# A change to a kernel

A Trainium2 kernel in raw Bass. Each change is traced through the code before it is run; then its result is given, and at the end why.

## The inputs

The reference program's inputs, by name, type and shape:

~~~text
L0_attn_x: float32 [2, 1024, 128]
L0_attn_wq: float32 [1024, 128]
L0_attn_wk: float32 [1024, 128]
L0_attn_wv: float32 [1024, 128]
L0_attn_wo: float32 [128, 1024]
L0_ffn_router_w: float32 [128, 8]
L0_ffn_router_b: float32 [8]
L0_ffn_w1: float32 [8, 128, 256]
L0_ffn_b1: float32 [8, 256]
L0_ffn_w2: float32 [8, 256, 128]
L0_ffn_b2: float32 [8, 128]
L1_attn_qkv: float32 [384, 128]
L1_attn_wo: float32 [128, 128]
L1_ffn_fast_b: float32 [16, 16]
L1_ffn_w_fc: float32 [512, 128]
L1_ffn_w_proj: float32 [128, 512]
L1_ffn_u: float32 [512, 16]
L1_ffn_v: float32 [16, 128]
L1_ffn_gate: float32 []
~~~

## The kernel

This version passes the check below. Parts that the changes do not touch are left out, as marked.

~~~python
# ... lines 1 to 3 stand in the diff
from concourse import mybir
F32 = mybir.dt.float32
BF16 = mybir.dt.bfloat16
U32 = mybir.dt.uint32
ALU = mybir.AluOpType
ACT = mybir.ActivationFunctionType
AX = mybir.AxisListType
P = 128
B, S, D = 2, 1024, 128
T = B * S
NT = T // P
ST = S // P
BANK = 512
TPB = BANK // P
NB = T // BANK
HEADS = 16
# ... lines 20 to 22 left out
DH1 = D // HEADS
HPG = 4
G1 = HEADS // HPG
E, TOPK, F0 = 8, 2, 256
CAP = -(-T * TOPK * 5 // (E * 4))
FC0 = F0 // P
UNITS = FC0 * NB
F1 = 512
FC1 = F1 // P
# ... lines 32 to 40 stand in the diff
PARTS = 3
STACK = PARTS * PARTS * DH1
KIB = 1024
REGION = 160
C_IDENT, C_CAUSAL, C_UPPER, C_IOTA, C_END = 0, 128, 256, 384, 392
# ... lines 46 to 53 left out
def rotary_table():
    inv = (1.0 / np.float32(10000.0) ** (np.arange(0, DH1, 2, dtype=np.float32) / np.float32(DH1))).astype(np.float32)
    angle = np.arange(S, dtype=np.float32)[None, :] * inv[:, None]
# ... lines 57 to 68 stand in the diff
        self.rounds = []
        self.at_step = [[] for _ in range(self.n + 8)]
# ... lines 71 to 78 left out
        for step in range(self.n + 8):
            if 2 <= step < self.n + 2:
                c, b, qt, h = self.items[step - 2]
# ... lines 82 to 84 left out
            if project:
                c, at = divmod(step, self.per)
                for c2, b2, start in ((c, 1, 1), (c + 1, 0, self.per // B + 1)):
# ... lines 88 to 93 stand in the diff
    def add(self, step, what, args, engines):
        for e in engines:
# ... lines 96 to 101 stand in the diff
        return 0 <= i < self.n and self.items[i][3] == self.heads - 1
    def split_number(self, c, b, what, j):
        return ((c * B + b) - 1) * 4 + what * 2 + j
    def projected(self, c, b, what, j, engine):
        return next(n for w, args, n in self.rounds if w == "P" and args == (c, b, what, j))[engine]
    def projection(self, c, b, what, j):
        return next(r for r, (w, args, _) in enumerate(self.rounds) if w == "P" and args == (c, b, what, j))
# ... lines 109 to 119 left out
def build(nc, x, w0, wo0, router_w, router_b, w1, b1, w2, b2, wl1, wo1, fast_bT, w_fc, w_proj, uT, v, gate,
          consts, rotary, out):
    with ExitStack() as ctx:
        def sb(name, shape, dt=F32):
            return ctx.enter_context(nc.sbuf_tensor(name, shape, dt))
        def sem(name):
            return ctx.enter_context(nc.semaphore(name))
        region_at = -(-nc.sbuf_base // 64) * 64
        sb("region", [P, (REGION * KIB + region_at - nc.sbuf_base) // 4 + 8])
        def at(kib, name, shape, dt=F32):
            return nc.alloc_sbuf_tensor_at(name, shape, dt, offset=region_at + kib * KIB)
# ... lines 131 to 135 left out
        V0 = at(112, "V0", [P, B, ST, P])
        PT0 = at(120, "PT0", [P, 2, HPC, S])
# ... lines 138 to 144 stand in the diff
        lg, ex, top, before, wgt, sel0, sel1, keep = (router[:, n, :, :] for n in range(8))
        idx = at(52, "idx", [P, NT, 8], U32)
        selb = at(53, "selb", [P, NT, E], BF16)
        beforeb = at(54, "beforeb", [P, NT, E], BF16)
# ... lines 149 to 161 stand in the diff
        xn = at(148, "xn", [P, NT, D])
        relu = at(0, "relu", [P, FC1, T])
        X = sb("X", [P, NT, D])
        xnT = sb("xnT", [P, T])
# ... lines 166 to 176 left out
        ident = cst[:, C_IDENT:C_IDENT + P]
# ... lines 178 to 182 left out
        nmax = sb("nmax", [P, 4])
        scratch = sb("scratch", [1, 3])
# ... lines 185 to 191 stand in the diff
        rbs = sb("rbs", [1, E])
# ... lines 193 to 199 stand in the diff
        uTs = sb("uTs", [RANK, F1])
        vs = sb("vs", [RANK, D])
# ... lines 202 to 210 left out
        split = nc.dram_tensor("split", (2, PARTS, D, T), BF16, kind="Internal").ap()
        factors = nc.dram_tensor("factors", (CH0 * B, HPC, S), F32, kind="Internal").ap()
        pS = [ctx.enter_context(nc.psum_tensor(f"pS{i}", [P, 2 * BANK], F32)) for i in range(2)]
        pT = [ctx.enter_context(nc.psum_tensor(f"pT{i}", [P, BANK], F32)) for i in range(TBANKS)]
        pO = ctx.enter_context(nc.psum_tensor("pO", [P, BANK], F32))
        bank = [pS[0][:, 0:BANK], pS[0][:, BANK:2 * BANK], pS[1][:, 0:BANK], pS[1][:, BANK:2 * BANK],
                pT[0][:, :], pT[1][:, :], pT[2][:, :], pO[:, :]]
        ld_x, ld_c = sem("ld_x"), sem("ld_c")
        ld_w0, ld_w = sem("ld_w0"), sem("ld_w")
        ld_rot = sem("ld_rot")
        ld_half = [sem("ld_half0"), sem("ld_half1")]
        ld_w1 = [sem("ld_w1_0"), sem("ld_w1_1")]
        ld_w2 = [sem("ld_w2_0"), sem("ld_w2_1")]
# ... lines 224 to 228 left out
        yn_ready = [sem(f"yn_ready{k}") for k in range(5)]
        x_added = [sem(f"x_added{k}") for k in range(5)]
        xn_ready = [sem(f"xn_ready{k}") for k in range(5)]
        tr_done = [sem(f"tr_done{k}") for k in range(5)]
        xnT_ready = [sem(f"xnT_ready{k}") for k in range(5)]
        y_done = [sem(f"y_done{k}") for k in range(5)]
        dens_inverted, turned, turned_copied, factors_out, factors_in, rescaled = (sem(n) for n in ("dens_inverted", "turned", "turned_copied", "factors_out", "factors_in", "rescaled"))
        split_step, wide_ready, ld_wo1 = sem("split_step"), sem("wide_ready"), sem("ld_wo1")
        names = ["s", "mx", "z", "p", "t", "cp_act", "cp_dve", "rd1", "rd", "o", "rs", "n"]
# ... lines 238 to 246 stand in the diff
        rank_done = sem("rank_done")
# ... lines 248 to 254 stand in the diff
        w1e_done, w2e_done, we_ready = sem("w1e_done"), sem("w2e_done"), sem("we_ready")
# ... lines 256 to 261 stand in the diff
            for j in range(NB):
                sp.dma_start(X[:, j * TPB:(j + 1) * TPB, :],
                             x[j * BANK:(j + 1) * BANK, :].rearrange("(n p) d -> p n d", p=P)).then_inc(ld_x, 16)
# ... lines 265 to 305 left out
            for c in range(CH0):
# ... lines 307 to 309 left out
                if c + 1 < CH0:
                    sp.wait_ge(A[0]["t"], plan.projection(c, 1, 2, 1) + 1)
                    sp.dma_start(w0s[:, :, :], w0[c + 1, :, :, :]).then_inc(ld_w0, 16)
                spread(2 * c)
                if c + 1 < CH0:
# ... lines 315 to 351 stand in the diff
                             X[:, j * TPB:(j + 1) * TPB, :]).then_inc(stored, 16)
            sp.wait_ge(stored, 16 * NB)
        @block.gpsimd
        def _(pool):
            def powers(k):
                for what, j in stage_order(k):
                    if what == "y moments":
                        power_of(k, 0, j)
                    if what == "y norm":
                        t = slice(j * TPB, (j + 1) * TPB)
                        pool.wait_ge(yn_ready[k], j + 1)
                        pool.tensor_tensor(X[:, t, :], X[:, t, :], yn[:, j % 2, :, :], ALU.add).then_inc(x_added[k], 1)
                    if what == "x moments":
                        power_of(k, 1, j)
            def power_of(k, w, j):
                r = rstd[:, w, j * TPB:(j + 1) * TPB]
                pool.wait_ge(var[w][k], j + 1)
                pool.tensor_tensor(r, r, power[:, :], ALU.pow).then_inc(rst[w][k], 1)
# ... lines 370 to 411 left out
            for half in range(CH0 * B):
# ... lines 413 to 417 left out
                values = attnT[:, half % B, half // B, :]
                pool.wait_ge(A[0]["n"], (half + 1) * ST)
# ... lines 420 to 430 stand in the diff
        def _(act):
            def copies_T(k):
                for j in range(NB):
                    act.wait_ge(tr_done[k], j + 1)
                    nc.scalar.copy(xnT[:, j * BANK:(j + 1) * BANK], bank[4 + j]).then_inc(xnT_ready[k], 1)
            def projected(a, args, p):
# ... lines 437 to 446 left out
                elif what == 1:
                    nc.scalar.copy(Kh[0:DH0, b, 0, cols], p[0:DH0, :])
                    i = nc.scalar.copy(Kh[DH0:P, b, 1, cols], p[DH0:P, :])
# ... lines 450 to 455 stand in the diff
            def attention(k):
                a, plan = A[k], L[k]
                PT = PT0 if k == 0 else PT1
                def rounds_out(i):
                    for r in plan.at_step[i]:
                        what, args, copies = plan.rounds[r]
                        if "act" not in copies:
                            continue
# ... lines 464 to 469 stand in the diff
                        if g >= 2:
                            act.wait_ge(a["o"], g - 1)
                        nc.scalar.copy(PT[:, g % 2, h, k0 * P:(k0 + nk) * P], pT[r % TBANKS][:, 0:nk * P])\
                            .then_inc(a["cp_act"], 1)
                def exponential(i):
                    if i < plan.n:
                        _, b, qt, h = plan.items[i]
# ... lines 477 to 490 left out
                        nc.scalar.activation(probs[:, i % NPROB, 0:n], src[:, 0:n], ACT.Exp,
                                             bias=nmax[:, i % 4:i % 4 + 1], scale=-1.0,
                                             accum_out=total).then_inc(a["p"], 1)
                for i in range(plan.n + QUEUED + 1):
# ... lines 495 to 497 left out
                        exponential(i)
                        rounds_out(i)
# ... lines 500 to 505 stand in the diff
                projected(A[0], L[0].rounds[r][1], pT[r % TBANKS][:, :])
            attention(0)
            act.wait_ge(lowA_done, 1)
            nc.scalar.activation(lowA[:, :], bank[4][0:RANK, 0:D], ACT.Copy, scale=gates[:, 0:1]).then_inc(lowA_ready, 1)
            act.wait_ge(w1e_done, 1)
            nc.scalar.copy(w1e[:, :], bank[5]).then_inc(we_ready, 1)
            act.wait_ge(w2e_done, 1)
            nc.scalar.copy(w2e[:, :, :], bank[6]).then_inc(we_ready, 1)
# ... lines 514 to 568 stand in the diff
                nc.scalar.copy(xnT[:, j * BANK:(j + 1) * BANK], bank[4 + j % 2]).then_inc(xnT_ready[3], 1)
                for f in range(FC1 + 1):
                    if f < FC1:
                        u = j * FC1 + f
                        act.wait_ge(fc_done, u + 1)
                        nc.scalar.activation(relu[:, f, j * BANK:(j + 1) * BANK], bank[6 + f % 2], ACT.Relu).then_inc(relu_ready, 1)
# ... lines 575 to 579 left out
        def _(dve):
            def moments(k, w, j, tile):
                for n in range(j * TPB, (j + 1) * TPB):
                    i = nc.vector.bn_stats(stats[:, w, n, :], tile(n))
                i.then_inc(st[w][k], 1)
                dve.wait_ge(st[w][k], 2 * j + 1)
                for n in range(j * TPB, (j + 1) * TPB):
                    i = nc.vector.bn_aggr(mv[:, w, n, :], stats[:, w, n, :])
                i.then_inc(st[w][k], 1)
                dve.wait_ge(st[w][k], 2 * j + 2)
                nc.vector.tensor_scalar_add(rstd[:, w, j * TPB:(j + 1) * TPB], mv[:, w, j * TPB:(j + 1) * TPB, 1], EPS)\
                    .then_inc(var[w][k], 1)
            def norm(k, w, j, tile, to, done):
                dve.wait_ge(rst[w][k], j + 1)
                for n in range(j * TPB, (j + 1) * TPB):
                    i = nc.vector.tensor_scalar(to(n), tile(n), mv[:, w, n, 0:1], rstd[:, w, n:n + 1],
                                                ALU.subtract, ALU.mult)
                i.then_inc(done, 1)
            def norm_stage(k, y, y_ready):
                for what, j in stage_order(k):
                    if what == "y moments":
                        y_ready(j)
                        moments(k, 0, j, y)
                    if what == "y norm":
                        if j >= 2:
                            dve.wait_ge(x_added[k], j - 1)
                        norm(k, 0, j, y, lambda n: yn[:, j % 2, n % TPB, :], yn_ready[k])
                    if what == "x moments":
                        if k > 0:
                            dve.wait_ge(x_added[k], j + 1)
                        else:
                            dve.wait_ge(ld_x, 16 * (j + 1))
                        moments(k, 1, j, lambda n: X[:, n, :])
                    if what == "x norm":
                        norm(k, 1, j, lambda n: X[:, n, :], lambda n: xn[:, n, :], xn_ready[k])
# ... lines 615 to 628 left out
            def copy_turned(half):
                dve.wait_ge(turned, half + 1)
# ... lines 631 to 636 stand in the diff
                def outputs(g):
# ... lines 638 to 683 left out
                for i in range(plan.n + QUEUED + 2):
# ... lines 685 to 694 left out
                    if i < plan.n:
# ... lines 696 to 701 stand in the diff
                            continue
# ... lines 703 to 728 left out
            nc.vector.tensor_scalar(half_down[:, :], wsc[:, :], -0.5, None, ALU.mult).then_inc(q_d, 1)
# ... lines 730 to 732 left out
                return lambda j: dve.wait_ge(y_done[k], j + 1)
# ... lines 734 to 741 stand in the diff
            dve.wait_ge(r_, 1)
            nc.vector.tensor_tensor(lg, logits,
                                    m1[:, :].rearrange("p (n o) -> p n o", o=1).to_broadcast([P, NT, E]),
                                    ALU.subtract).then_inc(r_, 1)
# ... lines 746 to 781 left out
            nc.vector.tensor_tensor(wgt, wgt, keep, ALU.mult).then_inc(wgt_ready, 1)
            dve.wait_ge(wgt_ready, 1)
            for j in range(NB):
# ... lines 785 to 830 stand in the diff
            norm_stage(4, y_tile, y_ready(4))
        @block.tensor
        def _(pe):
# ... lines 834 to 840 left out
            def project(args, p):
                _, b, what, j = args
# ... lines 843 to 845 left out
                for t in range(TPB):
# ... lines 847 to 852 stand in the diff
                if half >= 1:
                    pe.wait_ge(turned_copied, half)
# ... lines 855 to 881 left out
            def attention(k):
                a, plan = A[k], L[k]
                def scores(i):
# ... lines 885 to 888 left out
                    if k == 0 and i % (plan.per // B) == 0:
                        if i == 0:
                            for e2 in ("act", "dve"):
                                pe.wait_ge(a["cp_" + e2], plan.projected(c, b, 1, 1, e2))
# ... lines 893 to 900 stand in the diff
                        if c0 >= c1:
                            continue
                        last = c1 == qt + 1
                        if k == 0:
# ... lines 905 to 914 stand in the diff
                    else:
                        nc.tensor.matmul(pS[i % 2][:, (off + qt) * P:(off + qt + 1) * P], identb[:, :], causalb[:, :],
                                         start=False, stop=True).then_inc(a["s"], 1)
                for i in range(plan.n + QUEUED + 1):
# ... lines 919 to 925 left out
                    if i < plan.n + 2:
                        if i >= 2:
                            pe.wait_ge(a["p"], i - 1)
                        for r in plan.at_step[i]:
                            what, args, copies = plan.rounds[r]
# ... lines 931 to 933 left out
                            if what == "P":
# ... lines 935 to 940 stand in the diff
                                    m = nc.tensor.transpose(pT[r % TBANKS][:, kt * P:(kt + 1) * P],
# ... lines 942 to 981 left out
            pe.wait_ge(xnT_ready[1], NB)
            for n in range(NT):
                nc.tensor.matmul(bank[4][:, n * E:(n + 1) * E], xnT[:, n * P:(n + 1) * P], rws[:, :],
# ... lines 985 to 1012 stand in the diff
            pe.wait_ge(wgt_ready, 1)
# ... lines 1014 to 1017 left out
            for n in range(NT):
                if n % TPB == 0:
                    pe.wait_ge(wgT_ready, n // TPB + 1)
                m = nc.tensor.matmul(bank[4 + n // TPB][:, (n % TPB) * P:(n % TPB + 1) * P], wgT[:, n * P:(n + 1) * P],
# ... lines 1022 to 1059 stand in the diff
            pe.wait_ge(ld_wo1, 16)
            for n in range(NT):
# ... lines 1062 to 1113 left out
    args = [nc.dram_tensor(f"in_{n}", a.shape, mybir.dt.from_np(a.dtype), kind="ExternalInput").ap() for n, a in arrays.items()]
# ... lines 1115 to 1118 left out
~~~

## The check

Each version is built for the chip and then run in the instruction-level simulator with its race detector on. The run must end, and the outputs must be finite and agree with the reference within bounds. A version can fail by a data race, a semaphore race, a deadlock, NaN or inf, wrong values, a read of memory that it has not written, or a refusal by the build. The simulator fills memory that was never written with NaN and refuses most reads of bytes that still belong to an earlier tile. The race detector takes semaphore waits and drains, with what follows from them, as order. Queue order serves between TensorE's matmuls and transposes, except in the row-tile case below; on another engine it does not order a compute instruction's write after an earlier compute instruction's read, whatever the distance. It also counts as data races, when nothing orders them, two engines on one PSUM bank and 32-partition quadrant, reads included; two matmuls from different row tiles of one tiling mode into one bank and quadrant; and two Pool instructions in which different Q7 cores both read or both write the same 16 partitions, the cores being counted from each operand's start partition. A wait on an engine's compute instruction covers its earlier compute instructions. Most reads of SBUF or PSUM bytes last written under another tensor's name are refused, padding included.

## Change 1, to the kernel above

~~~diff
--- before.py
+++ after.py
@@ -1,3 +1,4 @@
+import collections
 from contextlib import ExitStack
 import numpy as np
 import concourse.bass as bass
@@ -32,9 +33,9 @@
 RANK = 16
 NPROB = 3
 TBANKS = 3
-PROJ1 = (0, 1, 2, 3, 6, 7)
+PROJ1 = (6, 7, 2, 3)
 QUEUED = 4
-NMASK = 4
+NMASK = 3
 EPS = 1e-5
 MASKED = -1e30
 F32R = mybir.dt.float32r
@@ -57,12 +58,23 @@
     cos, sin = np.cos(angle), np.sin(angle)
     cos8, sin8 = np.concatenate([cos, cos]), np.concatenate([-sin, sin])
     return np.ascontiguousarray(np.stack([np.tile(cos8, (HEADS, 1)), np.tile(sin8, (HEADS, 1))], 1), np.float32)
+NORM_STEPS = {1: ("ym", 2), 2: ("ym", 3), 4: ("yn", 2), 5: ("yn", 3), 7: ("xm", 2), 8: ("xm", 3), 10: ("xn", 2), 11: ("xn", 3)}
+ROTATE_STEPS = {38: ("cos", 2), 39: ("cos", 3), 41: ("add", 2), 42: ("add", 3), 44: ("left", 2, 0), 47: ("left", 2, 1),
+                53: ("left", 3, 0), 57: ("left", 3, 1)}
+PART_STEPS = {43: (2, 0), 46: (2, 1), 51: (3, 0), 55: (3, 1)}
+SECOND_BATCH = collections.defaultdict(list)
+for _j in (2, 3):
+    SECOND_BATCH[11 + _j].append(("N", _j))
+    for _what in range(5):
+        SECOND_BATCH[16 + 2 * ((_j - 2) * 5 + _what)].append(("Q", (_j, _what)))
 class Attention:
     def __init__(self, heads, turns, copies, project):
         self.heads = heads
         tiles = list(range(ST)) if heads > 2 else [t + h * (ST // 2) for t in range(ST // 2) for h in range(2)]
         order = [(0, qt) for qt in tiles] + [(1, qt) for qt in reversed(tiles)]
         self.order = [(c, b, qt) for c in range(turns) for b, qt in order]
+        if heads > 2:
+            self.order = [(c, b, qt) for b in range(B) for c in range(turns) for qt in (tiles if c % 2 == 0 else reversed(tiles))]
         self.items = [(c, b, qt, h) for c, b, qt in self.order for h in range(heads)]
         self.n = len(self.items)
         self.per = self.n // turns
@@ -88,6 +100,9 @@
                     u, odd = divmod(at - start, 2)
                     if 0 <= u < 6 and not odd and c2 < turns:
                         self.project(step, c2, b2, u)
+            if not project:
+                for r, args in SECOND_BATCH[step]:
+                    self.add(step, r, args, ["act"])
             self.done_by.append(dict(self.copied))
     def project(self, step, c, b, u):
         self.add(step, "P", (c, b, u // 2, u % 2), ["act", "dve"] if (c, b) == (0, 0) and u // 2 < 2 else ["act"])
@@ -96,6 +111,10 @@
             self.copied[e] += 1
         self.at_step[step].append(len(self.rounds))
         self.rounds.append((what, args, {e: self.copied[e] for e in engines}))
+    def side(self, what, args):
+        return next(r for r, (w, a, _) in enumerate(self.rounds) if (w, a) == (what, args))
+    def side_copied(self, what, args):
+        return self.rounds[self.side(what, args)][2]["act"]
     def group(self, i):
         return i // self.heads
     def ends_group(self, i):
@@ -138,7 +157,7 @@
         raw = at(156, "raw", [P, 2, BANK])
         probs = at(136, "probs", [P, NPROB, S])
         yn = at(136, "yn", [P, 2, TPB, D])
-        hT = at(0, "hT", [P, 2, FC0, T])
+        hT = at(0, "hT", [P, 2, FC0, S])
         acc = at(32, "acc", [P, NT, D])
         wgT = at(40, "wgT", [E, T])
         router = at(48, "router", [P, 8, NT, E])
@@ -149,13 +168,17 @@
         attn1T = at(0, "attn1T", [P, B, G1, S])
         V1 = at(32, "V1", [P, NT, P])
         Zb = at(40, "Zb", [P, NMASK, S], BF16)
-        Sm = at(48, "Sm", [P, NMASK, S])
-        cs = at(56, "cs", [P, 2, S])
+        Sm = at(46, "Sm", [P, NMASK, S])
+        parts1 = at(58, "parts1", [P, PARTS, S], BF16)
         QS = at(64, "QS", [P, B, HPG, S], BF16)
         KS = at(80, "KS", [P, B, HPG, S], BF16)
-        rot = at(96, "rot", [P, 8, S])
+        rot = [at(96, "rot0", [P, 4, S]), at(16, "rot1", [P, 4, S])]
         PT1 = at(96, "PT1", [P, 2, HPG, S])
-        parts = at(136, "parts", [P, 2, PARTS, S], BF16)
+        parts0 = at(136, "parts0", [P, 2, PARTS, S], BF16)
+        yn2 = at(132, "yn2", [P, 2, TPB, D])
+        cos = at(148, "cos", [P, S])
+        sin = at(156, "sin", [P, S])
+        xn2 = at(152, "xn2", [P, ST, D])
         rdb = at(128, "rdb", [P, 2, P])
         rs = at(129, "rs", [P, 2, P])
         wo1s = at(130, "wo1s", [P, G1, D])
@@ -185,7 +208,6 @@
         m1 = sb("m1", [P, NT])
         idxf = sb("idxf", [P, NT, TOPK])
         gsum = sb("gsum", [P, NT])
-        wcol = sb("wcol", [P, 2, NT])
         w0s = sb("w0s", [P, 3, P])
         wo0s = sb("wo0s", [P, CH0, D])
         rws = sb("rws", [P, E])
@@ -193,7 +215,6 @@
         w1s = sb("w1s", [P, 2, F0])
         w2s = sb("w2s", [P, 2, FC0, D])
         b1s = sb("b1s", [P, E, FC0])
-        b1e = sb("b1e", [P, 2, FC0])
         b2s = sb("b2s", [E, D])
         wl1s = sb("wl1s", [P, 5, P])
         fbs = sb("fbs", [RANK, RANK])
@@ -238,9 +259,8 @@
         A = [{n: sem(f"a{k}_{n}") for n in names} for k in range(2)]
         proj1, proj1_copied = sem("proj1"), sem("proj1_copied")
         pO_cleared = sem("pO_cleared")
-        rope, rope_sin, part_a, part_v, part_stored = sem("rope"), sem("rope_sin"), sem("part_a"), sem("part_v"), [sem("part_stored0"), sem("part_stored1")]
+        rope_cos, rope_sin, rope_done, part_a, part_v, part_stored = sem("rope_cos"), sem("rope_sin"), sem("rope_done"), sem("part_a"), sem("part_v"), sem("part_stored")
         ld_stack = [sem("ld_stack0"), sem("ld_stack1")]
-        b1_ready = sem("b1_ready")
         lg_done = sem("lg_done")
         r_ = sem("router_step")
         ex_ready = sem("ex_ready")
@@ -248,7 +268,6 @@
         wgt_ready = sem("wgt_ready")
         wgT_done, wgT_ready = sem("wgT_done"), sem("wgT_ready")
         b2_done = sem("b2_done")
-        wcol_ready = sem("wcol_ready")
         up_done, h_ready, down_done, added = sem("up_done"), sem("h_ready"), sem("down_done"), sem("added")
         q_d, q_p = sem("scales_ready"), sem("quant_step")
         lowA_done, lowA_ready = sem("lowA_done"), sem("lowA_ready")
@@ -256,6 +275,15 @@
         fc_done, relu_ready, sq_ready = sem("fc_done"), sem("relu_ready"), sem("sq_ready")
         stored = sem("stored")
         L = [Attention(HPC, CH0, ["act", "dve"], True), Attention(HPG, G1, ["act"], False)]
+        per_batch = FC0 * S // BANK
+        def split_step_of(i, j):
+            return 2 * j + i + 1 if i < 2 else 2 * i + j + 1
+        def down_bank(m, j):
+            return 4 + j + (2 * (m % 2) if m < E else 0)
+        def part_of(i):
+            return parts0[:, i, :, :] if i < 2 else parts1[:, :, :]
+        def rotated(i, swapped):
+            return rot[i // 2][:, 2 * (i % 2) + swapped, :]
         block = ctx.enter_context(nc.Block())
         @block.sync
         def _(sp):
@@ -315,37 +343,46 @@
                     halves(c + 1, 0)
             spread(B * CH0 - 1)
             sp.wait_ge(y_done[1], NB)
-            sp.dma_start(cs[:, :, :], rotary).then_inc(ld_rot, 16)
             sp.dma_start(wo1s[:, :, :], wo1).then_inc(ld_wo1, 16)
-            with sp.Fori(0, E // 2 - 1) as t:
-                for e in range(2):
-                    sp.wait_ge(up_done, (t * 2 + e) * UNITS + UNITS)
-                    sp.dma_start(w1s[:, e, :], w1[bass.ds(t * 2 + 2 + e, 1), :, :].rearrange("o p f -> p (o f)")).then_inc(ld_w1[e], 16)
-                    sp.wait_ge(down_done, (t * 2 + e) * NB + NB)
-                    sp.dma_start(w2s[:, e, :, :], w2[bass.ds(t * 2 + 2 + e, 1), :, :].rearrange("o (c p) d -> p (o c) d", p=P)).then_inc(ld_w2[e], 16)
-            def stacks(b, g):
+            sp.wait_ge(tr_done[1], NB)
+            sp.dma_start(cos[:, :], rotary[:, 0, :]).then_inc(ld_rot, 16)
+            sp.dma_start(sin[:, :], rotary[:, 1, :]).then_inc(ld_rot, 16)
+            for m in range(2, B * E):
+                e = m % E
+                sp.wait_ge(up_done, (m - 1) * per_batch)
+                sp.dma_start(w1s[:, m % 2, :], w1[e, :, :]).then_inc(ld_w1[m % 2], 16)
+                sp.wait_ge(down_done, (m - 1) * (S // BANK))
+                sp.dma_start(w2s[:, m % 2, :, :], w2[e, :, :].rearrange("(c p) d -> p c d", p=P)).then_inc(ld_w2[m % 2], 16)
+            def stacks(half):
+                b, g = divmod(half, G1)
                 def heads(w, parts):
                     return split[w, parts, g * (HPG * DH1):(g + 1) * (HPG * DH1), b * S:(b + 1) * S]\
                         .rearrange("k (h d) s -> k d h s", h=HPG)
                 for i in range(PARTS):
                     for j in range(PARTS):
                         row = (i * PARTS + j) * DH1
-                        sp.dma_start(QS[row:row + DH1, b, :, :], heads(0, slice(i, i + 1)).rearrange("k d h s -> (k d) h s"))\
-                            .then_inc(ld_stack[b], 16)
-                        sp.dma_start(KS[row:row + DH1, b, :, :], heads(1, slice(j, j + 1)).rearrange("k d h s -> (k d) h s"))\
-                            .then_inc(ld_stack[b], 16)
-            for i in range(2):
-                sp.wait_ge(part_a, 2 * i + 2)
-                sp.wait_ge(part_v, 2 * i + 2)
-                sp.dma_start(split[i, :, :, 0:S].rearrange("k p s -> p k s"), parts[:, i, :, :]).then_inc(part_stored[i], 16)
-            for b in range(B):
-                for i in range(2):
-                    sp.wait_ge(part_stored[i], 16 * (b + 1))
-                stacks(b, 0)
-            for g in range(G1 - 1):
-                for b in range(B):
-                    sp.wait_ge(A[1]["s"], g * L[1].per + (b + 1) * L[1].per // B)
-                    stacks(b, g + 1)
+                        sp.dma_start(QS[row:row + DH1, half % 2, :, :], heads(0, slice(i, i + 1)).rearrange("k d h s -> (k d) h s"))\
+                            .then_inc(ld_stack[half % 2], 16)
+                        sp.dma_start(KS[row:row + DH1, half % 2, :, :], heads(1, slice(j, j + 1)).rearrange("k d h s -> (k d) h s"))\
+                            .then_inc(ld_stack[half % 2], 16)
+            def store(i):
+                sp.wait_ge(part_a, split_step_of(i, 1))
+                sp.wait_ge(part_v, split_step_of(i, 1))
+                b = i // 2
+                sp.dma_start(split[i % 2, :, :, b * S:(b + 1) * S].rearrange("k p s -> p k s"), part_of(i)).then_inc(part_stored, 16)
+            store(0)
+            store(1)
+            sp.wait_ge(part_stored, 32)
+            stacks(0)
+            stacks(1)
+            for half in range(2, G1 * B):
+                sp.wait_ge(A[1]["s"], (half - 1) * (L[1].per // B))
+                if half == G1:
+                    sp.wait_ge(part_stored, 64)
+                stacks(half)
+                if half == 2:
+                    store(2)
+                    store(3)
             for j in range(NB):
                 sp.wait_ge(x_added[4], j + 1)
                 sp.dma_start(out[j * BANK:(j + 1) * BANK, :].rearrange("(n p) d -> p n d", p=P),
@@ -420,11 +457,23 @@
                 pool.wait_ge(factors_in, 16 * HPC * (half + 1))
                 pool.tensor_tensor(values, values, rsb0, ALU.mult).then_inc(rescaled, 1)
             powers(1)
-            powers(2)
-            pool.wait_ge(ld_rot, 16)
-            for i in range(4):
-                pool.wait_ge(proj1_copied, 5 * (i // 2 * 2 + 1) + i % 2 * 2 + 2)
-                pool.tensor_tensor(rot[:, 2 * i + 1, :], rot[:, 2 * i + 1, :], cs[:, 1, :], ALU.mult).then_inc(rope_sin, 1)
+            for b in range(B):
+                banks = range(b * NB // B, (b + 1) * NB // B)
+                for j in banks:
+                    power_of(2, 0, j)
+                for j in banks:
+                    pool.wait_ge(yn_ready[2], j + 1)
+                    t = slice(j * TPB, (j + 1) * TPB)
+                    pool.tensor_tensor(X[:, t, :], X[:, t, :], yn2[:, j % 2, :, :], ALU.add).then_inc(x_added[2], 1)
+                for j in banks:
+                    power_of(2, 1, j)
+                pool.wait_ge(ld_rot, 32)
+                for i in (2 * b, 2 * b + 1):
+                    if b == 0:
+                        pool.wait_ge(proj1_copied, 5 + 2 * i + 2)
+                    else:
+                        pool.wait_ge(A[1]["cp_act"], L[1].side_copied("Q", (3, 2 * (i - 2) + 1)))
+                    pool.tensor_tensor(rotated(i, 1), rotated(i, 1), sin[:, :], ALU.mult).then_inc(rope_sin, 1)
             powers(3)
             powers(4)
         @block.scalar
@@ -450,6 +499,18 @@
                 else:
                     i = nc.scalar.copy(V0[:, b, j * TPB:(j + 1) * TPB, :], p)
                 i.then_inc(a["cp_act"], 1)
+            def projected1(j, what, p):
+                if what == 4:
+                    return nc.scalar.copy(V1[:, j * TPB:(j + 1) * TPB, :], p)
+                return nc.scalar.copy(rotated(j // 2 * 2 + what // 2, what % 2)[:, j % 2 * BANK:(j % 2 + 1) * BANK], p)
+            def part(i, j):
+                if i == 3 and j == 0:
+                    act.wait_ge(part_stored, 48)
+                if j == 0:
+                    act.wait_ge(rope_done, i + 1)
+                else:
+                    act.wait_ge(part_v, split_step_of(i, 0))
+                nc.scalar.copy(part_of(i)[:, j, :], rotated(i, 0)).then_inc(part_a, 1)
             def factors_out(a, g):
                 act.wait_ge(a["o"], g + 1)
                 nc.scalar.copy(rs[:, g % 2, :], pO[:, P:2 * P]).then_inc(a["rs"], 1)
@@ -464,6 +525,12 @@
                         act.wait_ge(a["t"], r + 1)
                         if what == "P":
                             projected(a, args, pT[r % TBANKS][:, :])
+                            continue
+                        if what == "N":
+                            nc.scalar.copy(xnT[:, args * BANK:(args + 1) * BANK], pT[r % TBANKS][:, :]).then_inc(a["cp_act"], 1)
+                            continue
+                        if what == "Q":
+                            projected1(*args, pT[r % TBANKS][:, :]).then_inc(a["cp_act"], 1)
                             continue
                         item, k0, nk = args
                         h, g = plan.items[item][3], plan.group(item)
@@ -500,6 +567,8 @@
                     else:
                         rounds_out(i)
                         exponential(i)
+                        if i in PART_STEPS:
+                            part(*PART_STEPS[i])
             copies_T(0)
             for r in range(L[0].ahead):
                 act.wait_ge(A[0]["t"], r + 1)
@@ -514,55 +583,32 @@
             copies_T(1)
             act.wait_ge(r_, 2)
             nc.scalar.activation(ex[:, :, :], lg[:, :, :], ACT.Exp).then_inc(ex_ready, 1)
-            def gelus(e, buf):
-                act.wait_ge(b1_ready, e + 1)
-                for u in range(UNITS):
+            def gelus(m):
+                for u in range(per_batch):
                     f, j = u % FC0, u // FC0
-                    act.wait_ge(up_done, e * UNITS + u + 1)
-                    nc.scalar.activation(hT[:, buf, f, j * BANK:(j + 1) * BANK], bank[u % 4], ACT.Gelu,
-                                         bias=b1e[:, buf, f:f + 1]).then_inc(h_ready, 1)
-            gelus(0, 0)
+                    act.wait_ge(up_done, m * per_batch + u + 1)
+                    nc.scalar.activation(hT[:, m % 2, f, j * BANK:(j + 1) * BANK], bank[u % 4 if m < E else u % 2], ACT.Gelu,
+                                         bias=b1s[:, m % E, f:f + 1]).then_inc(h_ready, 1)
+            act.wait_ge(ld_w, 16 * 12)
+            gelus(0)
             for j in range(NB):
                 act.wait_ge(wgT_done, j + 1)
                 nc.scalar.copy(wgT[:, j * BANK:(j + 1) * BANK], bank[4 + j][0:E, :]).then_inc(wgT_ready, 1)
-            with act.Fori(0, E // 2 - 1) as t:
-                gelus(t * 2 + 1, 1)
-                gelus(t * 2 + 2, 0)
-            gelus(E - 1, 1)
-            def part(i, j):
-                if j == 0 and i >= 2:
-                    act.wait_ge(part_stored[i % 2], 16)
-                if j == 0:
-                    act.wait_ge(rope, 2 * i + 2)
-                else:
-                    act.wait_ge(part_v, 2 * i + 1)
-                nc.scalar.copy(parts[:, i % 2, j, :], rot[:, 2 * i, :]).then_inc(part_a, 1)
-            for j in range(-1, NB):
-                if j < NB - 1:
-                    act.wait_ge(tr_done[2], j + 2)
-                    nc.scalar.copy(xnT[:, (j + 1) * BANK:(j + 2) * BANK], bank[4 + (j + 1) % 2]).then_inc(xnT_ready[2], 1)
-                if j < 0:
-                    continue
-                for what in range(5):
-                    u = j * 5 + what
-                    p = bank[PROJ1[u % len(PROJ1)]]
-                    act.wait_ge(proj1, u + 1)
-                    if what < 4:
-                        to = rot[:, (j // 2) * 4 + what, (j % 2) * BANK:(j % 2 + 1) * BANK]
-                    else:
-                        to = V1[:, j * TPB:(j + 1) * TPB, :]
-                    nc.scalar.copy(to, p).then_inc(proj1_copied, 1)
-                    if u in (10, 12, 14, 16):
-                        part((u - 10) // 4, (u - 10) // 2 % 2)
-            for i in range(2, 4):
-                part(i, 0)
-                part(i, 1)
-                act.wait_ge(part_v, 2 * i + 2)
-                act.wait_ge(part_a, 2 * i + 2)
-                act.dma_start(split[i % 2, :, :, S:2 * S].rearrange("k p s -> p k s"), parts[:, i % 2, :, :])\
-                    .then_inc(part_stored[i % 2], 16)
-            act.wait_ge(part_stored[0], 32)
-            act.wait_ge(part_stored[1], 32)
+            for m in range(1, B * E):
+                gelus(m)
+                if m == E + 3:
+                    for j in range(2):
+                        act.wait_ge(tr_done[2], j + 1)
+                        nc.scalar.copy(xnT[:, j * BANK:(j + 1) * BANK], bank[2 + j]).then_inc(xnT_ready[2], 1)
+                if m in (E + 3, E + 4):
+                    j = m - E - 3
+                    for what in range(5):
+                        u = j * 5 + what
+                        act.wait_ge(proj1, u + 1)
+                        projected1(j, what, bank[PROJ1[u % len(PROJ1)]]).then_inc(proj1_copied, 1)
+                if m in (E + 5, E + 6):
+                    part(0, m - E - 5)
+                    part(1, m - E - 5)
             attention(1)
             for j in range(NB):
                 act.wait_ge(tr_done[3], j + 1)
@@ -631,6 +677,40 @@
                 if half >= 1:
                     dve.wait_ge(factors_out, 16 * half)
                 nc.vector.tensor_copy(factorsT[:, :], pO[0:HPC * ST, P:2 * P]).then_inc(turned_copied, 1)
+            def second_norm(what, j):
+                def tile(n):
+                    return acc[:, n, :] if what[0] == "y" else X[:, n, :]
+                if what == "ym":
+                    last = j // 2 * E + E - 1
+                    dve.wait_ge(added, NT + last * ST + (j % 2 + 1) * TPB)
+                    moments(2, 0, j, tile)
+                elif what == "yn":
+                    if j >= 2:
+                        dve.wait_ge(x_added[2], j - 1)
+                    norm(2, 0, j, tile, lambda n: yn2[:, j % 2, n % TPB, :], yn_ready[2])
+                elif what == "xm":
+                    dve.wait_ge(x_added[2], j + 1)
+                    moments(2, 1, j, tile)
+                else:
+                    if j >= 2:
+                        dve.wait_ge(tr_done[2], 2)
+                    norm(2, 1, j, tile, lambda n: xn2[:, n % ST, :], xn_ready[2])
+            def rotate(what, i):
+                if what == "cos":
+                    dve.wait_ge(ld_rot, 32)
+                    if i < 2:
+                        dve.wait_ge(proj1_copied, 5 + 2 * i + 1)
+                    else:
+                        dve.wait_ge(A[1]["cp_act"], L[1].side_copied("Q", (3, 2 * (i - 2))))
+                    nc.vector.tensor_tensor(rotated(i, 0), rotated(i, 0), cos[:, :], ALU.mult).then_inc(rope_cos, 1)
+                else:
+                    dve.wait_ge(rope_cos, i + 1)
+                    dve.wait_ge(rope_sin, i + 1)
+                    nc.vector.tensor_tensor(rotated(i, 0), rotated(i, 0), rotated(i, 1), ALU.add).then_inc(rope_done, 1)
+            def left(i, j):
+                to = rotated(i, 0) if j == 0 else part_of(i)[:, 2, :]
+                dve.wait_ge(part_a, split_step_of(i, j))
+                nc.vector.tensor_tensor(to, rotated(i, 0), part_of(i)[:, j, :], ALU.subtract).then_inc(part_v, 1)
             def attention(k, put):
                 a, plan = A[k], L[k]
                 PT = PT0 if k == 0 else PT1
@@ -696,6 +776,14 @@
                         maximum(i)
                     if summed:
                         spread(plan.group(i - 2))
+                    if k == 1 and i in NORM_STEPS:
+                        second_norm(*NORM_STEPS[i])
+                    if k == 1 and i in ROTATE_STEPS:
+                        what, *rest = ROTATE_STEPS[i]
+                        if what == "left":
+                            left(*rest)
+                        else:
+                            rotate(what, *rest)
                     for r in plan.at_step[i]:
                         what, args, copies = plan.rounds[r]
                         if "dve" not in copies:
@@ -734,8 +822,6 @@
             dve.wait_ge(ld_half[0], CH0 * (16 * 6))
             dve.wait_ge(ld_half[1], CH0 * (16 * 6))
             norm_stage(1, y_tile, y_ready(1))
-            nc.vector.tensor_copy(b1e[:, 0, :], b1s[:, 0, :]).then_inc(b1_ready, 1)
-            nc.vector.tensor_copy(b1e[:, 1, :], b1s[:, 1, :]).then_inc(b1_ready, 1)
             dve.wait_ge(lg_done, 1)
             logits = bank[4][:, 0:NT * E].rearrange("p (n e) -> p n e", n=NT)
             nc.vector.tensor_reduce(m1[:, :], logits, AX.X, ALU.max).then_inc(r_, 1)
@@ -785,46 +871,36 @@
                 dve.wait_ge(b2_done, j + 1)
                 nc.vector.tensor_copy(acc[:, j * TPB:(j + 1) * TPB, :], bank[4 + j].rearrange("p (n d) -> p n d", n=TPB))\
                     .then_inc(added, TPB)
-            def weighted_sums(t, more):
-                dve.wait_ge(added, t * (2 * NT) + NT)
-                nc.vector.memset(scratch[:, 0:1], 0.0)
-                for e in range(2):
-                    nc.vector.tensor_copy(wcol[:, e, :], wgt[:, :, bass.ds(t * 2 + e, 1)].rearrange("p n o -> p (n o)"))\
-                        .then_inc(wcol_ready, 1)
-                for e in range(2):
-                    if more:
-                        dve.wait_ge(h_ready, (t * 2 + e) * UNITS + UNITS)
-                        nc.vector.memset(scratch[:, 1 + e:2 + e], 0.0)
-                        nc.vector.tensor_copy(b1e[:, e, :], b1s[:, bass.ds(t * 2 + 2 + e, 1), :].rearrange("p o f -> p (o f)"))\
-                            .then_inc(b1_ready, 1)
-                    dve.wait_ge(wcol_ready, t * 2 + 2)
-                    for n in range(NT):
-                        if n % TPB == 0:
-                            dve.wait_ge(down_done, (t * 2 + e) * NB + n // TPB + 1)
-                        nc.vector.scalar_tensor_tensor(acc[:, n, :], bank[4 + n // TPB][:, (n % TPB) * P:(n % TPB + 1) * P],
-                                                       wcol[:, e, n:n + 1], acc[:, n, :], ALU.mult, ALU.add).then_inc(added, 1)
-            with dve.Fori(0, E // 2 - 1) as t:
-                weighted_sums(t, True)
-            weighted_sums(E // 2 - 1, False)
-            norm_stage(2, lambda n: acc[:, n, :], lambda j: dve.wait_ge(added, E * NT + (j + 1) * TPB))
-            dve.wait_ge(ld_rot, 16)
-            def left(i, j):
-                to = rot[:, 2 * i, :] if j == 0 else parts[:, i % 2, 2, :]
-                dve.wait_ge(part_a, 2 * i + j + 1)
-                nc.vector.tensor_tensor(to, rot[:, 2 * i, :], parts[:, i % 2, j, :], ALU.subtract).then_inc(part_v, 1)
-            for i in range(5):
-                if i < 4:
-                    dve.wait_ge(proj1_copied, 5 * (i // 2 * 2 + 1) + i % 2 * 2 + 1)
-                    nc.vector.tensor_tensor(rot[:, 2 * i, :], rot[:, 2 * i, :], cs[:, 0, :], ALU.mult).then_inc(rope, 1)
-                if i >= 1:
-                    left(i - 1, 0)
-                if i < 4:
-                    dve.wait_ge(rope, 2 * i + 1)
-                    dve.wait_ge(rope_sin, i + 1)
-                    nc.vector.tensor_tensor(rot[:, 2 * i, :], rot[:, 2 * i, :], rot[:, 2 * i + 1, :], ALU.add).then_inc(rope, 1)
-                if i >= 1:
-                    left(i - 1, 1)
-            dve.wait_ge(proj1_copied, 20)
+            def sums(m, banks):
+                for j in banks:
+                    dve.wait_ge(down_done, m * 2 + j + 1)
+                    dve.wait_ge(added, NT + ((m - 1) * ST + (j + 1) * TPB if m % E else 0))
+                    for t in range(TPB):
+                        n = m // E * ST + j * TPB + t
+                        nc.vector.scalar_tensor_tensor(acc[:, n, :], bank[down_bank(m, j)][:, t * P:(t + 1) * P],
+                                                       wgt[:, n, m % E:m % E + 1], acc[:, n, :], ALU.mult, ALU.add).then_inc(added, 1)
+            for m in range(E):
+                sums(m, (0, 1))
+            for what in ("ym", "yn", "xm", "xn"):
+                second_norm(what, 0)
+                second_norm(what, 1)
+                if what != "xn":
+                    sums(E + "ym yn xm xn".split().index(what) // 2, ("ym yn xm xn".split().index(what) % 2,))
+            sums(E + 1, (1,))
+            sums(E + 2, (0, 1))
+            sums(E + 3, (0, 1))
+            rotate("cos", 0)
+            rotate("cos", 1)
+            sums(E + 4, (0, 1))
+            rotate("add", 0)
+            rotate("add", 1)
+            left(0, 0)
+            left(1, 0)
+            sums(E + 5, (0, 1))
+            left(0, 1)
+            left(1, 1)
+            sums(E + 6, (0, 1))
+            sums(E + 7, (0, 1))
             nc.vector.memset(pO[:, 0:P], 0.0).then_inc(pO_cleared, 1)
             attention(1, lambda g, b, qt: attn1T[:, b, g, qt * P:(qt + 1) * P])
             norm_stage(3, y_tile, y_ready(3))
@@ -847,6 +923,18 @@
                     col = b * S + j * BANK + t * P
                     m = nc.tensor.matmul(p[:, t * P:(t + 1) * P], xnT[:, col:col + P], w0s[:, 2, :],
                                          start=True, stop=True)
+                return m
+            def transpose1(j, p):
+                pe.wait_ge(xn_ready[2], j + 1)
+                for t in range(TPB):
+                    m = nc.tensor.transpose(p[:, t * P:(t + 1) * P], xn2[:, (j * TPB + t) % ST, :], ident)
+                return m
+            def project1(j, which, p):
+                if which < 4:
+                    return nc.tensor.matmul(p, wl1s[:, which, :], xnT[:, j * BANK:(j + 1) * BANK], start=True, stop=True)
+                for t in range(TPB):
+                    m = nc.tensor.matmul(p[:, t * P:(t + 1) * P], xnT[:, (j * TPB + t) * P:(j * TPB + t + 1) * P],
+                                         wl1s[:, 4, :], start=True, stop=True)
                 return m
             def turn(half):
                 pe.wait_ge(dens_inverted, half + 1)
@@ -893,8 +981,9 @@
                         else:
                             pe.wait_ge(split_step, 2 * HPC * (plan.split_number(c, b, 1, 1) + 1))
                         pe.wait_ge(ld_half[b], (c + 1) * (16 * 6))
+                    half = i // (plan.per // B)
                     if k == 1 and i % (plan.per // B) == 0:
-                        pe.wait_ge(ld_stack[b], (c + 1) * (16 * 2 * PARTS * PARTS))
+                        pe.wait_ge(ld_stack[half % 2], (half // 2 + 1) * (16 * 2 * PARTS * PARTS))
                     off = shift(k, qt) // P
                     split_at = TPB - off
                     for c0, c1 in ((0, min(qt + 1, split_at)), (split_at, qt + 1)):
@@ -905,10 +994,10 @@
                             c1 = max(c1, 2)
                             lhs, rhs = Qs[:, b, h, q], (Kh, Kl)
                         else:
-                            lhs, rhs = QS[0:STACK, b, h, q], (KS[0:STACK],)
+                            lhs, rhs = QS[0:STACK, half % 2, h, q], (KS[0:STACK],)
                         for n, keys in enumerate(rhs):
                             m = nc.tensor.matmul(pS[i % 2][:, (off + c0) * P:(off + c1) * P], lhs,
-                                                 keys[:, b, h, c0 * P:c1 * P], start=(n == 0),
+                                                 keys[:, b if k == 0 else half % 2, h, c0 * P:c1 * P], start=(n == 0),
                                                  stop=(n == len(rhs) - 1 and (k == 0 or not last)))
                     if k == 0:
                         m.then_inc(a["s"], 1)
@@ -935,6 +1024,12 @@
                                 if args[1:] == (0, 0, 0):
                                     pe.wait_ge(ld_w0, args[0] * 16 + 16)
                                 m = project(args, pT[r % TBANKS][:, :])
+                            elif what == "N":
+                                m = transpose1(args, pT[r % TBANKS][:, :])
+                            elif what == "Q":
+                                j, which = args
+                                pe.wait_ge(a["cp_act"], plan.side_copied("N", j))
+                                m = project1(j, which, pT[r % TBANKS][:, :])
                             else:
                                 item, k0, nk = args
                                 for kt in range(nk):
@@ -985,28 +1080,28 @@
                                  start=(n == 0), stop=False, skip_group_check=True)
             nc.tensor.matmul(bank[4][:, 0:NT * E], onesf[:, :], rbs[:, :].rearrange("o (n e) -> o n e", n=1).to_broadcast([1, NT, E]),
                              start=False, stop=True, skip_group_check=True).then_inc(lg_done, 1)
-            def up(e, buf, first=False):
-                pe.wait_ge(ld_w1[buf], (e - buf) * 8 + 16)
-                for u in range(UNITS):
-                    f, j = u % FC0, u // FC0
-                    if not first or u >= 4:
-                        pe.wait_ge(h_ready, e * UNITS + u - 3)
-                    nc.tensor.matmul(bank[u % 4], w1s[:, buf, f * P:(f + 1) * P], xnT[:, j * BANK:(j + 1) * BANK],
-                                     start=True, stop=True).then_inc(up_done, 1)
-            def down(e, buf):
-                pe.wait_ge(ld_w2[buf], (e - buf) * 8 + 16)
-                for n in range(NT):
-                    if n % TPB == 0:
-                        j = n // TPB
-                        pe.wait_ge(h_ready, e * UNITS + FC0 * (j + 1))
-                        pe.wait_ge(added, e * NT + (j + 1) * TPB)
-                    for f in range(FC0):
-                        m = nc.tensor.matmul(bank[4 + n // TPB][:, (n % TPB) * P:(n % TPB + 1) * P],
-                                             hT[:, buf, f, n * P:(n + 1) * P], w2s[:, buf, f, :],
-                                             start=(f == 0), stop=(f == FC0 - 1))
-                    if n % TPB == TPB - 1:
-                        m.then_inc(down_done, 1)
-            up(0, 0, first=True)
+            def up(m):
+                pe.wait_ge(ld_w1[m % 2], 16 * (m // 2 + 1))
+                for u in range(per_batch):
+                    f, j = u % FC0, m // E * 2 + u // FC0
+                    if m >= 1:
+                        pe.wait_ge(h_ready, m * per_batch + u - 1 if m > E or u >= 2 and m == E else m * per_batch + u - 3)
+                    nc.tensor.matmul(bank[u % 4 if m < E else u % 2], w1s[:, m % 2, f * P:(f + 1) * P],
+                                     xnT[:, j * BANK:(j + 1) * BANK], start=True, stop=True).then_inc(up_done, 1)
+            def down(m):
+                pe.wait_ge(ld_w2[m % 2], 16 * (m // 2 + 1))
+                for j in range(2):
+                    last = m - 2 if m <= E else m - 1
+                    pe.wait_ge(h_ready, m * per_batch + FC0 * (j + 1))
+                    pe.wait_ge(added, NT + (last * ST + (j + 1) * TPB if last >= 0 else 0))
+                    for t in range(TPB):
+                        for f in range(FC0):
+                            n = j * TPB + t
+                            i = nc.tensor.matmul(bank[down_bank(m, j)][:, t * P:(t + 1) * P],
+                                                 hT[:, m % 2, f, n * P:(n + 1) * P], w2s[:, m % 2, f, :],
+                                                 start=(f == 0), stop=(f == FC0 - 1))
+                    i.then_inc(down_done, 1)
+            up(0)
             pe.wait_ge(r_, 8 + NT)
             nc.tensor.matmul(bank[5][:, 0:NT * E], upperb[:, :], selb[:, :, :], start=True, stop=False)
             nc.tensor.matmul(bank[5][:, 0:NT * E], onesb[:, :], beforeb[:, :, :], start=False, stop=True).then_inc(rank_done, 1)
@@ -1022,38 +1117,24 @@
                                      b2s[:, :], start=True, stop=True)
                 if n % TPB == TPB - 1:
                     m.then_inc(b2_done, 1)
-            with pe.Fori(0, E // 2 - 1) as t:
-                for e in range(2):
-                    up(t * 2 + e + 1, 1 - e)
-                    down(t * 2 + e, e)
-            up(E - 1, 1)
-            down(E - 2, 0)
-            down(E - 1, 1)
-            pe.wait_ge(added, (E + 1) * NT)
-            for j in range(-1, NB):
-                if j < NB - 1:
-                    pe.wait_ge(xn_ready[2], j + 2)
-                    if j >= 1:
-                        pe.wait_ge(xnT_ready[2], j)
-                    for t in range(TPB):
-                        m = nc.tensor.transpose(bank[4 + (j + 1) % 2][:, t * P:(t + 1) * P], xn[:, (j + 1) * TPB + t, :], ident)
-                    m.then_inc(tr_done[2], 1)
-                if j < 0:
-                    continue
-                pe.wait_ge(xnT_ready[2], j + 1)
-                for what in range(5):
-                    u = j * 5 + what
-                    if u >= len(PROJ1):
-                        pe.wait_ge(proj1_copied, u - len(PROJ1) + 1)
-                    p = bank[PROJ1[u % len(PROJ1)]]
-                    if what < 4:
-                        m = nc.tensor.matmul(p, wl1s[:, what, :], xnT[:, j * BANK:(j + 1) * BANK], start=True, stop=True)
-                    else:
-                        for t in range(TPB):
-                            m = nc.tensor.matmul(p[:, t * P:(t + 1) * P], xnT[:, (j * TPB + t) * P:(j * TPB + t + 1) * P],
-                                                 wl1s[:, 4, :], start=True, stop=True)
-                    m.then_inc(proj1, 1)
-            pe.wait_ge(proj1_copied, 20)
+            for m in range(B * E):
+                if m + 1 < B * E:
+                    up(m + 1)
+                if m == E + 2:
+                    pe.wait_ge(h_ready, E * per_batch)
+                    for j in range(2):
+                        transpose1(j, bank[2 + j]).then_inc(tr_done[2], 1)
+                down(m)
+                if m in (E + 2, E + 3):
+                    j = m - E - 2
+                    pe.wait_ge(xnT_ready[2], 2)
+                    pe.wait_ge(added, NT + E * ST)
+                    for which in range(5):
+                        u = j * 5 + which
+                        if u >= len(PROJ1):
+                            pe.wait_ge(proj1_copied, u - len(PROJ1) + 1)
+                        project1(j, which, bank[PROJ1[u % len(PROJ1)]]).then_inc(proj1, 1)
+            pe.wait_ge(proj1_copied, 10)
             pe.wait_ge(pO_cleared, 1)
             attention(1)
             pe.wait_ge(A[1]["n"], len(L[1].order))
~~~

### Trace

1. Hunks in order.
- Constants: `PROJ1` becomes banks 6,7,2,3; `NMASK` becomes 3.
- Step tables and `Attention`: order by batch for heads > 2, plus "N" and "Q" rounds in L[1].
- Tensors: `hT` halved; `Sm`, `rot`, `parts0`, `parts1`, `cos`, `sin`, `yn2`, `xn2` placed; `wcol`, `b1e` dropped.
- Semaphores: `rope_cos`, `rope_done`, one `part_stored`.
- SP: weight loads unrolled over m=2..15, stacks by half, stores 0..3.
- Pool: stage 2 norm and sine products per batch.
- ACT: `gelus(m)`, bank 2/3 copies, `projected1`, `part`.
- DVE: `sums`, `second_norm`, `rotate`, `left`, steps inside attention.
- PE: `up(m)`, `down(m)`, `transpose1`, `project1`, half-indexed stacks.

2. Space map in KiB. `hT` 2·2·1024·4 B = 16: 0–16. `rot1` 16–32. `acc`/`V1` 32–40. `Zb` 6: 40–46. `Sm` 12: 46–58. `parts1` 6: 58–64. `QS` 64–80, `KS` 80–96, `rot0` 96–112, `PT1` 96–128, `rdb` 128, `rs` 129, `wo1s` 130–132, `yn2` 132–136, `parts0` and `probs` 136–148, `cos` 148–152, `xn2` 152–156, `sin` 156–160. All lie inside 160. The aliases need lifetimes: V1/acc, Sm/router, PT1/rot0, attn1T/(hT, rot1), probs/parts0, cos/xn.

3. PE banks in the expert loop. `per_batch` = 4. `up(1)` waits h_ready 1..4, which frees banks 0..3. `up(8)`: u=0 waits 29 (unit 28 used bank 0), u=2 waits 33 (unit 32, bank 0). `up(15)` u=3 waits 62: unit 61 used bank 1. `down(0)` and `down(1)` wait added 16. `down(2)` waits 20 and 24, the sums of m=0 in banks 4 and 5. `down(8)` has last=6, banks 4,5, last held by m=6. `down(9)` has last=8. All counts match.

4. Is `hT[m%2]` overwritten early? `gelus(m)` waits `up_done`, and `up(m)` is issued after `down(m-2)`; a wait on PE covers its earlier instructions. Closed. The weight loads wait `(m-1)*per_batch` and `(m-1)*2`, exactly the end of m-2; PE waits 16·(m//2+1). Closed.

5. DVE sums. Before m=9, j=0: added ≥ 16+64+4 = 84, which `sums(8)` j=0 gives. The final value is 144. `ym` 2 waits 16+120+4 = 140 and `ym` 3 waits 144. The sequence 8.0, 8.1, 9.0, 9.1 is in order. The scalar `wgt[:, n, e:e+1]` is a [P,1] fp32 operand, legal on Vector.

6. Can m=10 stall? The transposes need xn_ready 2, which DVE reaches after `sums(9,(0,))`; `down(9)` is already issued. `h_ready` 32 frees banks 2 and 3. ACT copies them after `gelus(11)`, whose `up(11)` precedes the transposes. Projections use banks 6,7 after added 80 (all sums of m<8) and 2,3 after xnT_ready 2. From u=4 on, proj1_copied u-3 covers reuse. The xnT columns overwritten are batch 0's, last read by `up(7)`; later `up` calls read columns from 1024. No cycle.

7. Rotation, batch 0. `rotated(0,0)` is complete at u=5, count 6 = 5+0+1; `rotated(1,1)` at u=8, count 9. DVE waits 6 and 8, Pool 7 and 9. `split_step_of` gives 1,2 for j=0 and 3,4 for j=1, the order of ACT's `part` and DVE's `left`. ACT `part(0,0)` after `gelus(13)` needs rope_done 1, after `sums(12)`; what `down(12)` needs of ACT, `gelus(12)` included, comes before `part(0,0)`. `part(0,1)` after `gelus(14)` needs part_v 1. Each in-place subtraction waits on ACT's read, each second part on the subtraction.

8. The explicit `dve.wait_ge(proj1_copied, 20)` before the pO memset is gone. Does the memset race with ACT's read of bank 7 at u=9? ACT copies u=9 at m=12 and runs `part(0,0)` at m=13. DVE's `left(0,0)` waits part_a 1, which covers the copy. Closed.

9. Do the two stores on one semaphore mix? SP waits 32, their full sum, before stacking. Store 2 alone is then outstanding when ACT waits 48; store 3 needs part_a 8, which comes after that wait. Half 4 waits 64. The Trainium skill (DMA: Bandwidth & Descriptors) warns of two in-flight DMAs filling a partial count; no partial count is waited here. Also `ld_rot` is waited only at 32.

10. Stacks. PE starts half h at item 32h and waits 288·(h//2+1), 18 DMAs of 16 each. SP reloads after s ≥ (half-1)·32, the end of half-2. Half 3 is behind stores 2 and 3, which finish around step 57, while item 96 needs it. The new order visits batch 0 for four halves, matching `divmod(half, G1)`.

11. Attention schedule. DVE `xn` 2 and 3 fall at steps 10 and 11; PE's N rounds at 13 and 14; Q rounds 16 to 34. The Pool chain for batch 1 needs only `ym`, `yn`, `xm` in steps 1 to 8. DVE `cos` at 38 needs Q(3,0) from step 26. DVE adds at 41, ACT parts at 43, DVE left 44, ACT 46, DVE 47; ACT 51 waits store 2, which needs part_v 6 from step 47. Then 53, 55, 57. Each wait points to an earlier step, and of its own step exponential 51 needs only maximum 51. No cycle.

12. Aliases. V1 rows 0–7 are written after proj1, which follows xn_ready and so the acc reads; rows 8–15 after step 16, while their `acc` reads end at step 5. PT1 and probs follow scores, which follow ld_stack and part_stored 32, after all reads of `rot0` and `parts0`. attn1T batch 1 begins after item 128; rot1 ends at 57 and ld_stack for half 3 orders it. `cos` loads after tr_done[1]. `sin` lies on `raw`, from the first attention, finished before y_done[1]. Sm over `wgt`: pO_cleared follows all sums, and scores follow it.

13. `NMASK` 3: the slot waits stand in left-out lines. The printed chain helps: PE waits p ≥ i-2 at step i-1, so score i implies exponential i-3 done; slot i%3 last served i-3. The exact writers of `Zb` are not visible.

14. `b1s` is now read directly after ld_w 16·12. The load lines are left out, but the arguments outside ld_x, ld_c, ld_w0, w1, w2, wo1 and rotary number wo0, router_w, router_b, b1, b2, wl1, fast_bT, w_fc, w_proj, uT, v, gate: twelve. Consistent.

15. Nothing found fails. The riskiest new access is the pO memset over bank 7, closed by `dve.wait_ge(part_a, split_step_of(i, j))`. Residual risk lies in the hidden mask-ring waits and pT ring waits. The forecast is a pass.

Verdict before the run: it passes the check (chance of passing: 80 in 100).

### Result

The version passed the check. It also gave the right result on a Trainium2 chip.

## Why change 1 passed

A near version failed with a data race:

~~~text
RaceCondition: Single-core race (core 0)
READ(acc_60) without proper synchronization with prior op WRITE(acc_60) which is DVE instruction #1106, but this READ is only synchronized with DVE instructions through #1105.
[cut]
~~~

From that version to this one:

~~~diff
--- before.py
+++ after.py
@@ -682,4 +682,6 @@
                     return acc[:, n, :] if what[0] == "y" else X[:, n, :]
                 if what == "ym":
+                    last = j // 2 * E + E - 1
+                    dve.wait_ge(added, NT + last * ST + (j % 2 + 1) * TPB)
                     moments(2, 0, j, tile)
                 elif what == "yn":
@@ -873,4 +875,5 @@
                 for j in banks:
                     dve.wait_ge(down_done, m * 2 + j + 1)
+                    dve.wait_ge(added, NT + ((m - 1) * ST + (j + 1) * TPB if m % E else 0))
                     for t in range(TPB):
                         n = m // E * ST + j * TPB + t
~~~

The weakest place is `acc`. `scalar_tensor_tensor` in `sums` reads each row that the previous expert's instruction wrote, on the same Vector queue. `down_done` does not cover that write: `down(1)` waits only for `added` 16, and later `down(m)` for m ≤ 8 wait only for the sums of m-2. The added line in `sums` covers it: m=1, j=0 waits 16+0+4 = 20, m=9, j=0 waits 16+64+4 = 84, which `down(9)` waits for as well. For m=8 the value 16 suffices, since rows 8 to 15 hold only the `b2` copies. The line in `second_norm` does the same for `bn_stats`: 76 and 80 for banks 0 and 1, 140 and 144 for banks 2 and 3.

The near version lacks both lines. Its message names a READ of `acc_60` synchronized through DVE #1105 but not the WRITE #1106. Likely the write is the first of `sums(0)`, just past what `added` 16 covers, and the read is `sums(1)` on row 0; the message does not name the reader. The rule comes from the message and the Trainium skill (VectorE: DVE Perf Modes): program order does not make a same-engine read-after-write safe. Which of the two lines alone would fail was not run.

The trace in hindsight. Step 5 came nearest to the fault: it counted 84, 140 and 144 and found them met in order. It gave the values but never said why a Vector instruction must wait for the Vector engine's own `added`; it also passed over m=1 to 7 and `ym` 0 and 1 (76 and 80). Step 15 named the `pO` memset as the riskiest access, while the near failure lay in `acc`. Steps 12 (the end of `raw`), 13 (the mask ring) and 14 (twelve loads) rested on left-out lines. The pass settles these doubts for this check.

To carry over. When an accumulation on the Vector engine is re-scheduled, check that each read of the accumulator comes behind a wait that covers the last write to those rows, or an explicit drain; a wait on the matmul feeding it may cover only an older round.
